# A change to a kernel

A Trainium2 kernel in Tile for eight cores. Each change is traced through the code before it is run; then its result is given, and at the end why.

## The inputs

From the reference program:

~~~python
kernel_name = 'mk_flamingo_gated_d1_seqx_r4_7ec5dc'
~~~

The reference program's inputs, by name, type and shape, before any split over the cores:

~~~text
x: bfloat16 [32, 112, 256]
ctx_512: bfloat16 [32, 375, 128]
g_xattn: bfloat16 [1]
g_ffn: bfloat16 [1]
L0_xattn_Wq: bfloat16 [256, 256]
L0_xattn_bq: bfloat16 [256]
L0_xattn_Wk: bfloat16 [128, 256]
L0_xattn_bk: bfloat16 [256]
L0_xattn_Wv: bfloat16 [128, 256]
L0_xattn_bv: bfloat16 [256]
L0_xattn_Wo: bfloat16 [256, 256]
L0_xattn_bo: bfloat16 [256]
L0_ffn_Wg: bfloat16 [256, 8]
L0_ffn_W1: bfloat16 [8, 256, 1024]
L0_ffn_b1: bfloat16 [8, 1024]
L0_ffn_W2: bfloat16 [8, 1024, 256]
L0_ffn_b2: bfloat16 [8, 256]
~~~

## The kernel

This version passes the check below.

~~~python
import numpy as np
import ml_dtypes
import concourse.bass as bass
from concourse import mybir
from concourse.libnrt import CoreAddress, get_dma_mask_from_physical, logical_to_physical_core_id
dt = mybir.dt
AF = mybir.ActivationFunctionType
ALU = mybir.AluOpType
AX = mybir.AxisListType
BF, F32 = dt.bfloat16, dt.float32
ALL = ("core_a", "core_b", "hbm")
NB, LQ, LK, DM, DI, NH, DK = 4, 112, 375, 256, 128, 16, 16
KC = 125
NTOK, CAP, FF = 3584, 896, 1024
ROUNDS = 4
BIG = 8192.0
def input_shard_spec():
    return {
        "x": (ALL, None, None),
        "ctx_512": (ALL, None, None),
        "L0_ffn_W1": (ALL, None, None),
        "L0_ffn_b1": (ALL, None),
        "L0_ffn_W2": (ALL, None, None),
        "L0_ffn_b2": (ALL, None),
    }
def _tables():
    p = np.arange(128)
    bf = np.zeros((128, 704), np.float32)
    bf[:, 0:128] = np.eye(128)
    bf[:, 128:256] = np.arange(128)[None, :]
    bf[:, 256:384] = 1.0
    bf[:, 384:512] = -1.0 * (p[:, None] >= p[None, :])
    bf[:, 512:528] = -0.5 * ((p[:, None] % 16) == np.arange(16)[None, :])
    bf[:, 528:556] = np.arange(28)[None, :]
    bf[:, 576:592] = (p[:, None] % 16) == np.arange(16)[None, :]
    f = np.zeros((128, 160), np.float32)
    f[:, 0:128] = np.eye(128)
    f[:, 128] = p
    f[:, 129:136] = p[:, None] + 128.0 * np.arange(7)[None, :] + BIG + 0.5
    for k in range(ROUNDS):
        w = 2.0 / 33.0 ** (k + 1)
        f[:, 136 + 2 * k : 138 + 2 * k] = w
        f[:, 144 + 2 * k] = (p % 16 + 1) * w
        f[:, 145 + 2 * k] = (p % 16 + 17) * w
    for m in range(4):
        bf[:, 608 + m] = (p // 16) % 4 == m
    return bf.astype(ml_dtypes.bfloat16), f
def kernel(tc, ins, outs):
    nc = tc.nc
    v, a, g, t, sp = nc.vector, nc.scalar, nc.gpsimd, nc.tensor, nc.sync
    tb_np, tf_np = _tables()
    tb_d = nc.inline_tensor(tb_np, name="tabb")
    tf_d = nc.inline_tensor(tf_np, name="tabf")
    Hall = nc.dram_tensor("h_all", [NTOK, DM], BF)
    Dd = nc.dram_tensor("d_own", [NTOK, DM], BF)
    Hv = Hall[:, :].rearrange("(b r p) f -> r p b f", b=NB, r=8)
    Dv = Dd[:, :].rearrange("(b s p) f -> s p b f", b=NB, s=8)
    RG = [list(range(8))]
    with tc.sbuf_pool(name="sb", bufs=1) as sb, tc.psum_pool(name="ps", bufs=1) as ps:
        def S(shape, dtype, name, bufs=1):
            return sb.tile(shape, dtype, name=name, tag=name, bufs=bufs)
        def W(shape, dtype, name):
            return ps.tile(shape, dtype, name=name, tag="w", bufs=3)
        def W2(shape, dtype, name):
            return ps.tile(shape, dtype, name=name, tag="po", bufs=1)
        x_sb = S([LQ, NB, DM], BF, "x_sb")
        ctx = S([KC, 12, DI], BF, "ctx")
        wk = S([128, DM], BF, "wk")
        wv = S([128, DM], BF, "wv")
        wq = S([128, 2, DM], BF, "wq")
        wo = S([128, 2, DM], BF, "wo")
        tb = S([128, 704], BF, "tb")
        tf = S([128, 160], F32, "tf")
        wg = S([128, 2, 8], BF, "wg")
        bqc = S([128, 2], BF, "bqc")
        bvc = S([128, 2], BF, "bvc")
        bor = S([1, DM], BF, "bor")
        gg = S([128, 2], BF, "gg")
        w1 = S([128, 2, FF], BF, "w1")
        w2 = S([128, 8, DM], BF, "w2")
        b1c = S([128, 8], BF, "b1c")
        b2b = S([128, DM], BF, "b2b")
        zt = S([128, 1792], BF, "zt")
        vpad = S([KC, 12, NH, 32], BF, "vpad")
        eps = S([LQ, 1], F32, "eps")
        half = S([LQ, 1], F32, "half")
        phalf = S([128, 1], F32, "phalf")
        ctx_v = ins["ctx_512"][:, :, :].rearrange("b (c p) d -> p (b c) d", p=KC)
        x_v = ins["x"][:, :, :].rearrange("b p d -> p b d")
        sp.dma_start(x_sb[:, 0:1, :], x_v[:, 0:1, :])
        a.dma_start(ctx[:, 0:3, :], ctx_v[:, 0:3, :])
        sp.dma_start(tb[:, 0:128], tb_d[:, 0:128])
        a.dma_start(tb[:, 608:612], tb_d[:, 608:612])
        a.dma_start(wk[:], ins["L0_xattn_Wk"][:, :])
        a.dma_start(ctx[:, 3:12, :], ctx_v[:, 3:12, :])
        sp.dma_start(wq[:], ins["L0_xattn_Wq"][:, :].rearrange("(c p) n -> p c n", p=128))
        g.dma_start(bqc[:], ins["L0_xattn_bq"][:].rearrange("(c p) -> p c", p=128))
        sp.dma_start(tf[:], tf_d[:, :])
        sp.dma_start(x_sb[:, 1:4, :], x_v[:, 1:4, :])
        sp.dma_start(wv[:], ins["L0_xattn_Wv"][:, :])
        sp.dma_start(bvc[:], ins["L0_xattn_bv"][:].rearrange("(c p) -> p c", p=128))
        sp.dma_start(wo[:], ins["L0_xattn_Wo"][:, :].rearrange("(c p) n -> p c n", p=128))
        sp.dma_start(bor[:], ins["L0_xattn_bo"][:].rearrange("(o n) -> o n", o=1))
        sp.dma_start(gg[:, 0:1], ins["g_xattn"][:].rearrange("(o n) -> o n", o=1).broadcast_to([128, 1]))
        sp.dma_start(gg[:, 1:2], ins["g_ffn"][:].rearrange("(o n) -> o n", o=1).broadcast_to([128, 1]))
        sp.dma_start(tb[:, 128:608], tb_d[:, 128:608])
        sp.dma_start(wg[:], ins["L0_ffn_Wg"][:, :].rearrange("(c p) n -> p c n", p=128))
        ident, iota128 = tb[:, 0:128], tb[:, 128:256]
        onesm, ntri = tb[:, 256:384], tb[:, 384:512]
        maska, iota28 = tb[:, 512:528], tb[:, 528:556]
        maskj = tb[:, 576:592]
        identf = tf[:, 0:128]
        fin = S([LQ, NB, 8, DM], BF, "fin")
        L = S([128, NB, LQ], F32, "L")
        Lr = S([128, NB * LQ], F32, "Lr")
        Rcv = S([LQ, NB, 8, DM], BF, "Rcv")
        wu = S([128, 512], BF, "wu")
        v.memset(wu[:], 0.5)
        cm = tc.collective(replica_groups=RG, shared_outs=[Hall[:, :], Lr[:], Rcv[:], fin[:]], sems=13)
        with cm as cc:
            s_h, s_l, s_d, s_f = cc.sems[0:4], cc.sems[4], cc.sems[5:9], cc.sems[9:13]
            xn = S([LQ, NB, DM], BF, "xn")
            xnT = S([128, 2, NB, LQ], BF, "xnT")
            qp = S([128, 2, 4, NB, LQ], BF, "qp")
            q0 = S([128, 2, NB, LQ], BF, "q0")
            bq2 = S([128, 2], F32, "bq2")
            bqm = S([128, 4], F32, "bqm")
            msk = S([128, 4], F32, "msk")
            ctxT = S([128, 12, KC], BF, "ctxT")
            kT = S([128, 2, 12, KC], BF, "kT")
            x1 = S([LQ, NB, DM], F32, "x1")
            hrow = S([LQ, NB, DM], BF, "hrow")
            hT = S([128, 2, NB, LQ], BF, "hT")
            rca = S([LQ, NB, NH], F32, "rca")
            rok = S([LQ, NB, NH], BF, "rok")
            rbad = S([1, NB * NH], BF, "rbad")
            flagf = S([1, 1], F32, "flagf")
            flag = S([1, 1], dt.int32, "flag")
            bo2 = S([1, DM], BF, "bo2")
            bo3 = S([LQ, DM], F32, "bo3")
            xb = S([LQ, NB, DM], F32, "xb")
            ones1 = onesm[0:1, 0:128]
            wgr = S([128, 2, 8, 16], BF, "wgr")
            tg = S([128, 2], F32, "tg")
            b12 = S([128, 8], F32, "b12")
            wgc = S([128, 2, 1], BF, "wgc")
            wgs = S([128, 1], BF, "wgs")
            rr = S([128, 1], F32, "rr")
            lo = S([128, 1], F32, "lo")
            tabk = S([128, 32, 32], BF, "tabk")
            stp = S([128, ROUNDS, 2], F32, "stp")
            jst = S([128, ROUNDS, 2], F32, "jst")
            def stats_v(src):
                st = S([LQ, 6], F32, "lnst", 4)
                mv = S([LQ, 2], F32, "lnmv", 4)
                v.bn_stats(st[:], src)
                v.bn_aggr(mv[:], st[:])
                return mv
            def stats_a(mv):
                rs = S([LQ, 1], F32, "lnrs", 4)
                a.activation(rs[:], mv[:, 1:2], AF.Ln, bias=eps[:])
                a.activation(rs[:], rs[:], AF.Exp, scale=-0.5)
                return mv, rs
            def stats_g(mv):
                rs = S([LQ, 1], F32, "lnrs", 4)
                g.tensor_scalar(rs[:], mv[:, 1:2], 1e-5, None, ALU.add)
                g.tensor_tensor(rs[:], rs[:], half[:], ALU.pow)
                return mv, rs
            def lnapply(eng, src, dst, mr):
                eng.tensor_scalar(dst, src, mr[0][:, 0:1], mr[1][:], ALU.subtract, ALU.mult)
            def x_tr(b):
                pt = W([128, 2, LQ], BF, "ptx")
                for c in range(2):
                    t.transpose(pt[:, c, :], xn[:, b, 128 * c : 128 * c + 128], ident[:LQ, :LQ])
                v.tensor_copy(xnT[:, :, b, :], pt[:])
            def q_mm(b0, b1, hh, eng):
                n = (b1 - b0) * LQ
                pq = W([128, n], F32, "pq")
                for c in range(2):
                    t.matmul(pq[:], wq[:, c, 128 * hh : 128 * hh + 128], xnT[:, c, b0:b1].rearrange("p b i -> p (b i)"), start=c == 0, stop=c == 1)
                dst = q0[:, hh, b0:b1].rearrange("p b i -> p (b i)")
                if eng is a:
                    a.activation(dst, pq[:], AF.Identity, bias=bq2[:, hh : hh + 1])
                else:
                    v.tensor_scalar(dst, pq[:], bq2[:, hh : hh + 1], None, ALU.add)
            def q_mask(b0, b1, hh, eng=g):
                n = b1 - b0
                eng.tensor_tensor(
                    qp[:, hh, :, b0:b1].rearrange("p m b i -> p m (b i)"),
                    q0[:, hh, b0:b1].rearrange("p b i -> p (b i)").unsqueeze(1).broadcast_to([128, 4, n * LQ]),
                    tb[:, 608:612].unsqueeze(2).broadcast_to([128, 4, n * LQ]),
                    ALU.mult,
                )
            def warm(k, n=256, late=False):
                wt = W([128, 512], F32, "wt") if late else ps.tile([128, 512], F32, name="wt", tag="st", bufs=2)
                for _ in range(k):
                    t.matmul(wt[:, 0:n], wu[:, 0:128], wu[:, 0:n], start=True, stop=True)
            def ctx_tr(b, eng):
                pt = W([128, 3, 128], BF, "ptc")
                for c in range(3):
                    t.transpose(pt[:, c, :KC], ctx[:, 3 * b + c, :], ident[:KC, :KC])
                if eng is a:
                    a.activation(ctxT[:, 3 * b : 3 * b + 3, :], pt[:, :, :KC], AF.Copy)
                else:
                    v.tensor_copy(ctxT[:, 3 * b : 3 * b + 3, :], pt[:, :, :KC])
            def k_proj(b, hh, eng):
                pk = W([128, 3 * KC], F32, "pk")
                t.matmul(pk[:], wk[:, 128 * hh : 128 * hh + 128], ctxT[:, 3 * b : 3 * b + 3, :].rearrange("p c k -> p (c k)"), start=True, stop=True)
                dst = kT[:, hh, 3 * b : 3 * b + 3, :].rearrange("p c k -> p (c k)")
                if eng is a:
                    a.activation(dst, pk[:], AF.Copy)
                else:
                    v.tensor_copy(dst, pk[:])
            pks = {}
            def k_mm(b, hh):
                pk = W([128, 3 * KC], F32, "pk")
                t.matmul(pk[:], wk[:, 128 * hh : 128 * hh + 128], ctxT[:, 3 * b : 3 * b + 3, :].rearrange("p c k -> p (c k)"), start=True, stop=True)
                pks[b, hh] = pk
            def k_ev(b, hh):
                a.activation(kT[:, hh, 3 * b : 3 * b + 3, :].rearrange("p c k -> p (c k)"), pks[b, hh][:], AF.Copy)
            def v_proj(b, c):
                pv = W([KC, DM], F32, "pv")
                t.matmul(pv[:], ctxT[:, 3 * b + c, :], wv[:], start=True, stop=True)
                v.tensor_copy(vpad[:, 3 * b + c, :, 0:DK], pv[:].rearrange("p (h d) -> p h d", h=NH))
            sts, pTs, pos_ = {}, {}, {}
            def scores(s):
                b, c, hh = s // 6, s % 6 // 2, s % 2
                st = ps.tile([KC, 2, 512], F32, name="st", tag="st", bufs=2)
                sts[s] = st
                for j in range(2):
                    r0 = 64 * j
                    t.matmul(
                        st[:, j, 0:448].rearrange("p (a i) -> p a i", a=4),
                        kT[r0 : r0 + 64, hh, 3 * b + c, :],
                        qp[r0 : r0 + 64, hh, :, b, :],
                        start=True,
                        stop=True,
                        tile_position=(r0, 0),
                    )
            def expo(s):
                pT = S([KC, 2, 448], BF, "pT", 4)
                pTs[s] = pT
                a.activation(pT[:], sts[s][:, :, 0:448], AF.Exp, scale=0.25)
            def pv_mm(s):
                b, c, hh = s // 6, s % 6 // 2, s % 2
                if s % 6 == 0:
                    pos_[b] = W2([128, 4, LQ], F32, "po")
                po = pos_[b]
                for jj in range(2):
                    G = 2 * hh + jj
                    for j in range(4):
                        t.matmul(
                            po[32 * j : 32 * j + 32, G, :],
                            vpad[:, 3 * b + c, 4 * G + j, :],
                            pTs[s][:, jj, 112 * j : 112 * j + 112],
                            start=s % 6 == 0 and jj == 0,
                            stop=s % 6 == 5 and jj == 1,
                            tile_position=(0, 32 * j),
                        )
            fs = {}
            def f_oT(b):
                oT = S([128, 4, LQ], BF, "oT", 2)
                if b == NB - 1:
                    a.activation(oT[:, 2:4], pos_[b][:, 2:4], AF.Copy)
                    v.tensor_copy(oT[:, 0:2], pos_[b][:, 0:2])
                else:
                    v.tensor_copy(oT[:], pos_[b][:])
                fs[b, "oT"] = oT
            def f_at(b):
                oT = fs[b, "oT"]
                pn = W([LQ, 4, 4, 32], BF, "pn")
                for G in range(4):
                    t.transpose(pn[:, G].rearrange("p j d -> p (j d)"), oT[:, G, :], ident)
                rc = rca[:, b, :]
                pn2 = pn[:].rearrange("p g j d -> p (g j) d")
                v.reciprocal(rc, pn2[:, :, DK])
                at = S([LQ, NH, DK], BF, "at", 2)
                v.tensor_tensor(at[:], pn2[:, :, 0:DK], rc.unsqueeze(2).broadcast_to([LQ, NH, DK]), ALU.mult)
                fs[b, "at"] = at[:]
                if b == NB - 1:
                    rcl = S([LQ, NB, NH], F32, "rcl")
                    v.tensor_scalar(rcl[:], rca[:], 1e-20, 1e20, ALU.max, ALU.min)
                    v.tensor_tensor(rok[:], rcl[:], rca[:], ALU.is_equal)
            def f_flag():
                pfl = W([128, NB * NH], F32, "pfl")
                t.matmul(pfl[:], onesm[:LQ, :], rok[:].rearrange("p b h -> p (b h)"), start=True, stop=True)
                v.tensor_scalar(rbad[:], pfl[0:1, :], LQ - 0.5, 0.0, ALU.is_lt, ALU.add, accum_out=flagf[:])
                v.tensor_copy(flag[:], flagf[:])
            def f_aT(b):
                at = fs[b, "at"]
                pa = W([128, 2, LQ], BF, "pa")
                for c in range(2):
                    t.transpose(pa[:, c, :], at.rearrange("p h d -> p (h d)")[:, 128 * c : 128 * c + 128], ident[:LQ, :LQ])
                aT = S([128, 2, LQ], BF, "aT", 2)
                v.tensor_copy(aT[:], pa[:])
                fs[b, "aT"] = aT
            def f_x1(b):
                aT = fs[b, "aT"]
                py = W([LQ, DM], F32, "py")
                for c in range(2):
                    t.matmul(py[:], aT[:, c, :], wo[:, c, :], start=c == 0, stop=c == 1)
                v.scalar_tensor_tensor(x1[:, b, :], py[:], tg[:LQ, 0:1], xb[:, b, :], ALU.mult, ALU.add)
            def f_st(b):
                mv = stats_v(x1[:, b, :])
                fs[b, "mr"] = (stats_a if b >= NB - 2 else stats_g)(mv)
            def f_ln(b):
                lnapply(v, x1[:, b, :], hrow[:, b, :], fs[b, "mr"])
            def f_hT(b):
                ph = W([128, 2, LQ], BF, "ph")
                for c in range(2):
                    t.transpose(ph[:, c, :], hrow[:, b, 128 * c : 128 * c + 128], ident[:LQ, :LQ])
                v.tensor_copy(hT[:, :, b, :], ph[:])
            def f_L(b):
                pl = W([128, LQ], F32, "pl")
                for c in range(2):
                    t.matmul(pl[:], wgr[:, c].rearrange("p e j -> p (e j)"), hT[:, c, b, :], start=c == 0, stop=c == 1)
                v.tensor_copy(L[:, b, :], pl[:])
            def tg1():
                v.tensor_scalar(tg[:], gg[:], 2.0, 60.0, ALU.mult, ALU.min)
            def tg2():
                a.activation(tg[:], tg[:], AF.Exp)
                v.tensor_scalar(tg[:], tg[:], 1.0, None, ALU.add)
                v.reciprocal(tg[:], tg[:])
                v.tensor_scalar(tg[:], tg[:], -2.0, 1.0, ALU.mult, ALU.add)
            def bo3f():
                pb = W([LQ, DM], F32, "pb3")
                for c in range(2):
                    t.matmul(pb[:], bvc[:, c : c + 1].broadcast_to([128, LQ]), wo[:, c, :], start=c == 0, stop=False)
                t.matmul(pb[:], ones1[:, :LQ], bor[:], start=False, stop=True)
                v.tensor_scalar(bo3[:], pb[:], tg[:LQ, 0:1], None, ALU.mult)
            def xbf(b):
                g.tensor_tensor(xb[:, b], x_sb[:, b, :], bo3[:], ALU.add)
            def tabf():
                g.tensor_copy(tabk[:], iota128[:, 0:32].unsqueeze(2).broadcast_to([128, 32, 32]))
            def misc2a():
                pid = g.partition_id()
                g.tensor_copy(wgc[:], wg[:, :, bass.ds(pid, 1)])
                wg2 = S([128, 2], F32, "wg2")
                g.tensor_tensor(wg2[:], wgc[:].rearrange("p c o -> p (c o)"), wgc[:].rearrange("p c o -> p (c o)"), ALU.mult)
                g.tensor_tensor(wgs[:], wg2[:, 0:1], wg2[:, 1:2], ALU.add)
            def misc2b():
                pw = W([128, 1], F32, "pw")
                t.matmul(pw[:], onesm, wgs[:], start=True, stop=True)
                v.tensor_scalar(rr[:], pw[:], 1e-20, 16.3 * 16.3, ALU.add, ALU.mult)
                g.tensor_tensor(rr[:], rr[:], phalf[:], ALU.pow)
                g.tensor_scalar(lo[:], rr[:], -1.0, None, ALU.mult)
                g.tensor_scalar(stp[:].rearrange("p k t -> p (k t)"), tf[:, 136:144], rr[:], None, ALU.mult)
                g.tensor_scalar(jst[:].rearrange("p k t -> p (k t)"), tf[:, 144:152], rr[:], None, ALU.mult)
            ET = mybir.EngineType
            with tc.manual_schedule(engines={ET.PE, ET.Activation, ET.DVE, ET.Pool}):
                g.memset(eps[:], 1e-5)
                g.memset(half[:], -0.5)
                g.memset(phalf[:], 0.5)
                g.memset(zt[:], 0.0)
                g.memset(vpad[:, 3:12, :, DK:32], 0.0)
                a.preload_act_table_set("natural_log_exp_and_others")
                v.memset(vpad[:, 0:3], 0.0)
                v.memset(vpad[:, 0:3, :, DK : DK + 1], 1.0)
                warm(7, 512)
                v.tensor_copy(bq2[:], bqc[:])
                g.tensor_copy(msk[:], tb[:, 608:612])
                g.tensor_tensor(bqm[:], bqc[:, 1:2].broadcast_to([128, 4]), tb[:, 608:612], ALU.mult)
                mrs = [stats_a(stats_v(x_sb[:, 0, :]))]
                ctx_tr(0, a)
                warm(1)
                lnapply(v, x_sb[:, 0, :], xn[:, 0, :], mrs[0])
                x_tr(0)
                k_proj(0, 0, a)
                warm(2)
                q_mm(0, 1, 0, v)
                pq = W([128, LQ], F32, "pq")
                for c in range(2):
                    t.matmul(pq[:], wq[:, c, 128:256], xnT[:, c, 0, :], start=c == 0, stop=c == 1)
                q_mask(0, 1, 0, v)
                k_proj(0, 1, v)
                warm(3)
                for m in range(4):
                    a.activation(qp[:, 1, m, 0], pq[:], AF.Identity, bias=bqm[:, m : m + 1], scale=msk[:, m : m + 1])
                mrs.append(stats_g(stats_v(x_sb[:, 1, :])))
                g.memset(vpad[:, 3:12, :, DK : DK + 1], 1.0)
                ctx_tr(1, v)
                warm(4)
                scores(0)
                v_proj(0, 0)
                lnapply(v, x_sb[:, 1, :], xn[:, 1, :], mrs[1])
                scores(1)
                F = [[] for _ in range(34)]
                def at_slot(slot, fn, *args):
                    F[slot].append(lambda: fn(*args))
                def st_x(b):
                    mrs.append(stats_g(stats_v(x_sb[:, b, :])))
                def ln_x(b):
                    lnapply(g, x_sb[:, b, :], xn[:, b, :], mrs[b])
                def wgrf():
                    g.tensor_copy(wgr[:], wg[:].unsqueeze(3).broadcast_to([128, 2, 8, 16]))
                def b12f():
                    g.tensor_copy(b12[:], b1c[:])
                plan = [
                    (0, st_x, 2), (0, x_tr, 1), (0, warm, 2, 256, True),
                    (1, v_proj, 0, 1), (1, warm, 2, 256, True), (1, st_x, 3), (1, tg1),
                    (2, q_mm, 1, 2, 0, v), (2, q_mm, 1, 2, 1, v), (2, q_mask, 1, 2, 1), (2, q_mask, 1, 2, 0, v),
                    (3, k_proj, 1, 0, v), (3, k_mm, 1, 1), (3, v_proj, 0, 2), (3, ln_x, 2), (3, tg2),
                    (4, k_ev, 1, 1), (4, ctx_tr, 2, v), (4, ln_x, 3),
                    (5, v_proj, 1, 0), (5, bo3f), (5, xbf, 0),
                    (6, f_oT, 0), (6, x_tr, 2),
                    (7, v_proj, 1, 1),
                    (8, f_at, 0), (8, q_mm, 2, 3, 0, v), (8, q_mm, 2, 3, 1, v), (8, q_mask, 2, 3, 0), (8, q_mask, 2, 3, 1),
                    (9, v_proj, 1, 2), (9, k_proj, 2, 0, v), (9, k_mm, 2, 1),
                    (10, k_ev, 2, 1), (10, f_aT, 0), (10, x_tr, 3), (10, ctx_tr, 3, v), (10, wgrf), (10, xbf, 1),
                    (11, f_x1, 0), (11, v_proj, 2, 0),
                    (12, f_oT, 1), (12, q_mm, 3, 4, 0, v), (12, q_mask, 3, 4, 0),
                    (13, v_proj, 2, 1), (13, f_st, 0), (13, xbf, 2),
                    (14, f_at, 1), (14, q_mm, 3, 4, 1, v), (14, q_mask, 3, 4, 1),
                    (15, v_proj, 2, 2), (15, k_proj, 3, 0, v), (15, k_mm, 3, 1), (15, misc2a),
                    (16, k_ev, 3, 1), (16, f_aT, 1), (16, f_ln, 0), (16, xbf, 3),
                    (17, f_x1, 1), (17, v_proj, 3, 0), (17, f_hT, 0), (17, tabf), (17, b12f),
                    (18, f_oT, 2), (18, f_L, 0),
                    (19, v_proj, 3, 1), (19, f_st, 1),
                    (20, f_at, 2), (20, misc2b),
                    (21, f_aT, 2), (21, v_proj, 3, 2), (21, f_ln, 1),
                    (22, f_x1, 2), (22, f_hT, 1),
                    (23, f_st, 2), (23, f_L, 1),
                    (24, warm, 3, 256, True), (24, f_oT, 3),
                    (25, f_at, 3), (25, warm, 5, 256, True), (25, f_ln, 2),
                    (27, f_aT, 3), (27, f_flag), (27, warm, 2, 256, True), (27, f_hT, 2),
                    (28, f_x1, 3), (28, f_st, 3), (28, f_L, 2), (28, warm, 12, 256, True),
                    (29, f_ln, 3), (30, f_hT, 3), (30, warm, 2, 256, True), (30, f_L, 3), (30, warm, 12, 256, True),
                ]
                for slot, fn, *args in plan:
                    at_slot(slot, fn, *args)
                for s in range(34):
                    if s < 24:
                        expo(s)
                    if s >= 1 and s + 1 < 24:
                        scores(s + 1)
                    if s % 2 == 0 and 2 <= s <= 24:
                        pv_mm(s - 2)
                        pv_mm(s - 1)
                    for f in F[s]:
                        f()
                    if s == 7:
                        for i in range(4):
                            sp.dma_start(Dd[896 * i : 896 * (i + 1), :].rearrange("(p r) f -> p (r f)", p=128), zt[:])
                        sp.dma_start(b1c[:], ins["L0_ffn_b1"][0, :].rearrange("(c p) -> p c", p=128))
                        sp.dma_start(w1[:], ins["L0_ffn_W1"][0, :, :].rearrange("(c p) n -> p c n", p=128))
                        sp.dma_start(w2[:], ins["L0_ffn_W2"][0, :, :].rearrange("(c p) n -> p c n", p=128))
                        sp.dma_start(b2b[:], ins["L0_ffn_b2"][:, :].broadcast_to([128, DM]))
            redo = nc.values_load(flag[:], min_val=0, max_val=NB * NH)
            with tc.If(redo > 0):
                ata = S([LQ, NB, NH, DK], BF, "ata")
                kTv = kT[:].rearrange("p h (b c) k -> p h b (c k)", c=3)
                qpv = qp[:].rearrange("p h m b i -> p (h m) b i")
                vpv = vpad[:].rearrange("p (b c) h d -> p b c h d", c=3)
                with tc.For_i(0, NB, 1) as ib:
                    qs = S([128, 8, LQ], BF, "qs")
                    ks = S([128, 2, 3 * KC], BF, "ks")
                    vs = S([KC, 3, NH, DK], BF, "vs")
                    v.tensor_copy(qs[:], qpv[:, :, bass.ds(ib, 1), :].rearrange("p s b i -> p s (b i)"))
                    v.tensor_copy(ks[:], kTv[:, :, bass.ds(ib, 1), :].rearrange("p h b k -> p h (b k)"))
                    for c in range(3):
                        v.tensor_copy(vs[:, c], vpv[:, bass.ds(ib, 1), c, :, 0:DK].rearrange("p b h d -> p (b h) d"))
                    for h in range(NH):
                        G, m = h // 4, h % 4
                        hh, r0 = G // 2, 64 * (G % 2)
                        sc = W([LQ, 3 * KC], F32, "sc")
                        t.matmul(sc[:], qs[r0 : r0 + 64, 4 * hh + m, :], ks[r0 : r0 + 64, hh, :], start=True, stop=True, tile_position=(r0, 0))
                        mx = S([LQ, 1], F32, "mx", 2)
                        v.tensor_reduce(mx[:], sc[:], AX.X, ALU.max)
                        v.tensor_scalar(mx[:], mx[:], -0.25, None, ALU.mult)
                        pr_ = S([LQ, 3 * KC], BF, "prow", 2)
                        dn = S([LQ, 1], F32, "dn", 2)
                        a.activation(pr_[:], sc[:], AF.Exp, bias=mx[:], scale=0.25, accum_out=dn[:])
                        pst = W([KC, 3, 128], BF, "pst")
                        for c in range(3):
                            t.transpose(pst[:, c, :LQ], pr_[:, KC * c : KC * c + KC], ident[:LQ, :LQ])
                        prt = S([KC, 3, LQ], BF, "prt", 2)
                        v.tensor_copy(prt[:], pst[:, :, :LQ])
                        pov = W2([LQ, DK], F32, "pov")
                        for c in range(3):
                            t.matmul(pov[:], prt[:, c, :], vs[:, c, h, :], start=c == 0, stop=c == 2)
                        v.reciprocal(dn[:], dn[:])
                        v.tensor_scalar(ata[:, bass.ds(ib, 1), h, :].rearrange("p b d -> p (b d)"), pov[:], dn[:], None, ALU.mult)
                for b in range(NB):
                    fs[b, "at"] = ata[:, b]
                    f_aT(b)
                    f_x1(b)
                    f_st(b)
                    f_ln(b)
                    f_hT(b)
                    f_L(b)
            il = cc.remote_dma_broadcast_einops(Lr[:], L[:].rearrange("p b i -> p (b i)"), remote_sem=s_l, rearrange="R (S p) f -> S (R p) f")
            i_h = [cc.remote_dma_broadcast_einops(Hv[:, :, b], hrow[:, b], remote_sem=s_h[b], repeat="R p f -> S R p f", exact_deps=True) for b in range(NB)]
            cc.wait_inc(s_l, il, acquire=[Lr[:]])
            for b in range(NB):
                cc.wait_inc(s_h[b], i_h[b], acquire=[Hall[:, :]])
            junk = S([128, 448], BF, "junk")
            junk2 = S([128, 448], BF, "junk2")
            j32 = S([128, 32], BF, "j32")
            LT = S([LQ, 32], F32, "LT")
            lp = nc.allow_low_precision("partial counts of at most 224 are exact in bf16")
            lp.__enter__()
            def wrm(k, n=512):
                wt = W([128, 512], F32, "wt")
                for _ in range(k):
                    t.matmul(wt[:, 0:n], wu[:, 0:128], wu[:, 0:n], start=True, stop=True)
            with tc.manual_schedule(engines={ET.PE, ET.Activation, ET.DVE, ET.Pool}):
                thr = S([128, 2], F32, "thr", 2)
                v.tensor_scalar(thr[:], jst[:, 0], lo[:], None, ALU.add)
                plt = W([LQ, NB, 128], F32, "plt")
                for b in range(NB):
                    t.transpose(plt[:, b, :], Lr[:, b * LQ : b * LQ + LQ], identf)
                wrm(5, 256)
                for k in range(ROUNDS):
                    cnt = S([128, 2], BF, "cnt", 2)
                    v.tensor_scalar(junk[:], Lr[:], thr[:, 0:1], -224.0, ALU.is_ge, ALU.add, accum_out=cnt[:, 0:1])
                    a.activation(junk2[:], Lr[:], AF.Sign, bias=thr[:, 1:2], scale=-1.0, accum_out=cnt[:, 1:2])
                    pc = W2([128, 32], F32, "pc")
                    t.matmul(pc[:, 16:32], cnt[:, 1:2].broadcast_to([128, 128]), maska, start=True, stop=True)
                    t.matmul(pc[:, 0:16], cnt[:, 0:1].broadcast_to([128, 128]), maskj, start=True, stop=True)
                    wrm(6, 256)
                    if k + 1 < ROUNDS:
                        base = S([128, 2], F32, "base", 2)
                        v.tensor_scalar(base[:], jst[:, k + 1], lo[:], None, ALU.add)
                    if k == 1:
                        v.tensor_copy(LT[:].rearrange("p (b r) -> p b r", b=NB), plt[:].rearrange("p b (r j) -> p b r j", r=8)[:, :, :, 0])
                    m = S([128, 1], F32, "m", 2)
                    v.tensor_scalar(j32[:], pc[:], -896.0, 0.0, ALU.is_ge, ALU.add, accum_out=m[:])
                    if k + 1 < ROUNDS:
                        thr = S([128, 2], F32, "thr", 2)
                        v.scalar_tensor_tensor(thr[:], stp[:, k], m[:], base[:], ALU.mult, ALU.add)
                    lo2 = S([128, 1], F32, "lo2", 2)
                    v.scalar_tensor_tensor(lo2[:], m[:], stp[:, k, 0:1], lo[:], ALU.mult, ALU.add)
                    lo = lo2
                mk = S([LQ, 32], BF, "mk")
                v.tensor_scalar(mk[:], LT[:], lo[:LQ], None, ALU.is_ge)
                px = W2([128, 2, 32], F32, "px")
                t.matmul(px[:, 0, :], onesm[:LQ, :], mk[:], start=True, stop=True)
                t.matmul(px[:LQ, 1, :], ntri[:LQ, :LQ], mk[:], start=True, stop=True)
                incl = S([128, 32], F32, "incl")
                v.tensor_tensor_scan(incl[:], onesm[:, 0:32], px[:, 0, :], BIG, ALU.mult, ALU.add)
                pos = S([LQ, 32], F32, "pos")
                v.tensor_tensor(pos[:], px[:LQ, 1, :], incl[:LQ], ALU.add)
                posi = S([LQ, 32], dt.int32, "posi")
                v.scalar_tensor_tensor(posi[:], mk[:], -BIG, pos[:], ALU.mult, ALU.add)
                loi = S([LQ, 32], dt.int32, "loi")
                hii = S([LQ, 32], dt.int32, "hii")
                v.tensor_scalar(hii[:], posi[:], 5, None, ALU.logical_shift_right)
                v.tensor_scalar(loi[:], posi[:], 31, None, ALU.bitwise_and)
                hib = S([LQ, 32], BF, "hib")
                lob = S([LQ, 32], BF, "lob")
                v.tensor_copy(hib[:], hii[:])
                v.tensor_copy(lob[:], loi[:])
                A = [S([LQ, 32, 16], BF, f"A{h}") for h in range(2)]
                Bh = [S([LQ, 28, 16], BF, f"Bh{h}") for h in range(2)]
                Bi = [S([LQ, 28, 16], BF, f"Bi{h}") for h in range(2)]
                pi = W2([128, 7], F32, "pi")
                wrm(6)
                for h in range(2):
                    n0, n1 = 16 * h, 16 * h + 16
                    v.tensor_tensor(Bh[h][:], hib[:, n0:n1].unsqueeze(1).broadcast_to([LQ, 28, 16]), tabk[:LQ, 0:28, n0:n1], ALU.is_equal)
                    a.activation(Bi[h][:].rearrange("p n k -> p (n k)"), Bh[h][:].rearrange("p n k -> p (n k)"), AF.Copy, scale=tf[:LQ, 128:129])
                    v.tensor_tensor(A[h][:], lob[:, n0:n1].unsqueeze(1).broadcast_to([LQ, 32, 16]), tabk[:LQ, :, n0:n1], ALU.is_equal)
                    for n in range(16):
                        for q in range(4):
                            t.matmul(
                                pi[32 * q : 32 * q + 32, :],
                                A[h][:, :, n],
                                Bi[h][:, :, n].rearrange("p (k q) -> p q k", q=4)[:, q, :],
                                start=n0 + n == 0,
                                stop=n0 + n == 31,
                                tile_position=(0, 32 * q),
                            )
                wrm(16, 256)
                cmp = S([128, 7, 32], BF, "cmp")
                v.tensor_tensor(cmp[:], tf[:, 129:136].unsqueeze(2).broadcast_to([128, 7, 32]), incl[:].unsqueeze(1).broadcast_to([128, 7, 32]), ALU.is_ge)
                cix = S([128, 7], F32, "cix")
                v.tensor_reduce(cix[:], cmp[:], AX.X, ALU.add)
                v.tensor_scalar(cix[:], cix[:], 112.0, None, ALU.mult)
                idx = S([128, 7], dt.uint32, "idx")
                v.tensor_tensor(idx[:], pi[:], cix[:], ALU.add)
                a.preload_act_table(AF.Gelu)
            lp.__exit__(None, None, None)
            yg = S([128, 7, DM], BF, "yg")
            for k in range(7):
                g.indirect_dma_start(yg[:, k, :], None, Hall[:, :], bass.IndirectOffsetOnAxis(ap=idx[:, k : k + 1], axis=0))
            xT = S([128, 2, CAP], BF, "xT")
            gt = S([128, 7], F32, "gt")
            b2g = S([128, 7, DM], F32, "b2g")
            groups = [(0, 1), (1, 3), (3, 5), (5, 7)]
            scat = []
            hids = {}
            def w1_prep(gi):
                k0, k1 = groups[gi]
                pt = W([128, 2, 2, 128], BF, "ptg")
                for k in range(k0, k1):
                    for c in range(2):
                        t.transpose(pt[:, c, k - k0, :], yg[:, k, 128 * c : 128 * c + 128], ident)
                v.tensor_copy(xT[:, :, 128 * k0 : 128 * k1].rearrange("p c (k n) -> p c k n", n=128), pt[:, :, 0 : k1 - k0, :])
                hids[gi] = S([128, 8, 256], BF, "hid", 2)
            def gate_mm(gi):
                k0, k1 = groups[gi]
                pg = W2([128, 4], F32, "pg")
                for k in range(k0, k1):
                    for c in range(2):
                        t.matmul(pg[:, k - k0 : k - k0 + 1], xT[:, c, 128 * k : 128 * k + 128], wgc[:, c, :], start=c == 0, stop=c == 1)
                v.tensor_copy(gt[:, k0:k1], pg[:, 0 : k1 - k0])
            def w1_block(gi, f2):
                k0, k1 = groups[gi]
                N = 128 * (k1 - k0)
                pf = ps.tile([128, 2, 512], F32, name="pf", tag="st", bufs=2)
                for ff in range(2):
                    f = 2 * f2 + ff
                    for c in range(2):
                        t.matmul(pf[:, ff, 0:N], w1[:, c, 128 * f : 128 * f + 128], xT[:, c, 128 * k0 : 128 * k1], start=c == 0, stop=c == 1)
                for ff in range(2):
                    f = 2 * f2 + ff
                    a.activation(hids[gi][:, f, 0:N], pf[:, ff, 0:N], AF.Gelu, bias=b12[:, f : f + 1])
            def gate(gi):
                k0, k1 = groups[gi]
                a.activation(gt[:, k0:k1], gt[:, k0:k1], AF.Tanh, scale=0.5)
                v.tensor_scalar(gt[:, k0:k1], gt[:, k0:k1], 0.5, 0.5, ALU.mult, ALU.add)
                v.tensor_scalar(gt[:, k0:k1], gt[:, k0:k1], tg[:, 1:2], None, ALU.mult)
                for k in range(k0, k1):
                    v.tensor_scalar(b2g[:, k, :], b2b[:], gt[:, k : k + 1], None, ALU.mult)
            pys = {}
            def w2_part(gi, k, f0, f1):
                k0, k1 = groups[gi]
                if f0 == 0:
                    pys[k] = W([128, DM], F32, "py2")
                py = pys[k]
                for f in range(f0, f1):
                    t.matmul(py[:], hids[gi][:, f, 128 * (k - k0) : 128 * (k - k0) + 128], w2[:, f, :], start=f == 0, stop=f == 7)
                if f1 == 8:
                    ys = S([128, DM], BF, "ys", 4)
                    v.scalar_tensor_tensor(ys[:], py[:], gt[:, k : k + 1], b2g[:, k, :], ALU.mult, ALU.add)
                    sc = g.indirect_dma_start(Dd[:, :], bass.IndirectOffsetOnAxis(ap=idx[:, k : k + 1], axis=0), ys[:], None)
                    for o in scat:
                        tc.declare_no_dep(sc.ins, o.ins, reason="scatter rows are disjoint")
                    scat.append(sc)
            with tc.manual_schedule(engines={ET.PE, ET.Activation, ET.DVE, ET.Pool}):
                w1_prep(0)
                wrm(4, 256)
                cuts = [[0, 0, 0, 0, 0], [0, 1, 2, 3, 4], [0, 2, 4, 6, 8], [0, 1, 3, 5, 8]]
                for gi in range(len(groups)):
                    parts = []
                    if gi:
                        for k in range(*groups[gi - 1]):
                            parts += [(gi - 1, k, 2 * q, 2 * q + 2) for q in range(4)]
                    for f2 in range(4):
                        w1_block(gi, f2)
                        if f2 == 0:
                            gate_mm(gi)
                        if f2 == 1:
                            gate(gi)
                        for pt_ in parts[cuts[gi][f2] : cuts[gi][f2 + 1]]:
                            w2_part(*pt_)
                        if gi == 0:
                            wrm(2, 256)
                        if f2 == (3 if gi == 0 else 2) and gi + 1 < len(groups):
                            w1_prep(gi + 1)
                for k in range(*groups[-1]):
                    for f in range(0, 8, 2):
                        w2_part(len(groups) - 1, k, f, f + 2)
                wrm(14)
            for b in range(NB):
                i3 = cc.remote_dma_broadcast_einops(Rcv[:, b], Dv[:, :, b], remote_sem=s_d[b], rearrange="R S p f -> S p R f")
                cc.wait_inc(s_d[b], i3, acquire=[Rcv[:, b]])
            res = S([LQ, NB, DM], BF, "res")
            for b in range(NB):
                pr = W([LQ, DM], F32, "pr")
                for r in range(8):
                    t.matmul(pr[:], ident[:LQ, :LQ], Rcv[:, b, r, :], start=r == 0, stop=r == 7)
                v.tensor_tensor(res[:, b, :], pr[:], x1[:, b, :], ALU.add)
            ov = outs[0][:, :, :].rearrange("(r b) p f -> p b r f", r=8)
            for arm in tc.SwitchCoreId([ET.Pool, ET.SP], n=256):
                rank = arm.logical % 8
                base = arm.logical - rank
                phys = [logical_to_physical_core_id(base + r, arm.node_id_4) for r in range(8)]
                to = CoreAddress.from_physical(phys[0])
                masks = [get_dma_mask_from_physical(q, phys[0]) for q in phys]
                for b in range(NB):
                    cc.remote_dma(fin[:, b, rank, :], res[:, b, :], remote_sem=s_f[b], pid=to.pnc, routing_id=to.rid, dma_engine_mask=masks[rank])
                if rank == 0:
                    for b in range(NB):
                        cc.wait_inc(s_f[b], sum(m.bit_count() for m in masks), acquire=[fin[:, b]])
                        sp.dma_start(ov[:, b], fin[:, b])
~~~

## The check

Each version is built for the chip and then run in the instruction-level simulator with its race detector on. The run must end, and the outputs must be finite and agree with the reference within bounds. A version can fail by a data race, a semaphore race, a deadlock, NaN or inf, wrong values, a read of memory that it has not written, or a refusal by the build. The simulator fills memory that was never written with NaN and refuses most reads of bytes that still belong to an earlier tile. Tile gives a tile its slot at its first write; tiles of one tag take their slots in the order in which the code first writes them, while other ready work may be reordered; a deadlock over slots is found when the kernel is built. The race detector takes semaphore waits and drains, with what follows from them, as order. Queue order serves between TensorE's matmuls and transposes, except in the row-tile case below; on another engine it does not order a compute instruction's write after an earlier compute instruction's read, whatever the distance. It also counts as data races, when nothing orders them, two engines on one PSUM bank and 32-partition quadrant, reads included; two matmuls from different row tiles of one tiling mode into one bank and quadrant; and two Pool instructions in which different Q7 cores both read or both write the same 16 partitions, the cores being counted from each operand's start partition. A wait on an engine's compute instruction covers its earlier compute instructions. Most reads of SBUF or PSUM bytes last written under another tensor's name are refused, padding included.

## Change 1, to the kernel above

~~~diff
--- before.py
+++ after.py
@@ -116,9 +116,9 @@
         Rcv = S([LQ, NB, 8, DM], BF, "Rcv")
         wu = S([128, 512], BF, "wu")
         v.memset(wu[:], 0.5)
-        cm = tc.collective(replica_groups=RG, shared_outs=[Hall[:, :], Lr[:], Rcv[:], fin[:]], sems=13)
+        cm = tc.collective(replica_groups=RG, shared_outs=[Hall[:, :], Lr[:], Rcv[:], fin[:]], sems=14)
         with cm as cc:
-            s_h, s_l, s_d, s_f = cc.sems[0:4], cc.sems[4], cc.sems[5:9], cc.sems[9:13]
+            s_h, s_l, s_d, s_f, s_x = cc.sems[0:4], cc.sems[4], cc.sems[5:9], cc.sems[9:13], cc.sems[13]
             xn = S([LQ, NB, DM], BF, "xn")
             xnT = S([128, 2, NB, LQ], BF, "xnT")
             qp = S([128, 2, 4, NB, LQ], BF, "qp")
@@ -294,11 +294,20 @@
                 aT = S([128, 2, LQ], BF, "aT", 2)
                 v.tensor_copy(aT[:], pa[:])
                 fs[b, "aT"] = aT
-            def f_x1(b):
+            def f_py(b, py=None):
                 aT = fs[b, "aT"]
-                py = W([LQ, DM], F32, "py")
+                if b == NB - 1 and py is None:
+                    py = ps.tile([LQ, DM], F32, name="py3", tag="st", bufs=2)
+                elif py is None:
+                    py = W([LQ, DM], F32, "py")
                 for c in range(2):
                     t.matmul(py[:], aT[:, c, :], wo[:, c, :], start=c == 0, stop=c == 1)
+                fs[b, "py"] = py
+            def f_x1(b):
+                f_py(b)
+                f_x1e(b)
+            def f_x1e(b):
+                py = fs[b, "py"]
                 v.scalar_tensor_tensor(x1[:, b, :], py[:], tg[:LQ, 0:1], xb[:, b, :], ALU.mult, ALU.add)
             def f_st(b):
                 mv = stats_v(x1[:, b, :])
@@ -423,8 +432,7 @@
                     (24, warm, 3, 256, True), (24, f_oT, 3),
                     (25, f_at, 3), (25, warm, 5, 256, True), (25, f_ln, 2),
                     (27, f_aT, 3), (27, f_flag), (27, warm, 2, 256, True), (27, f_hT, 2),
-                    (28, f_x1, 3), (28, f_st, 3), (28, f_L, 2), (28, warm, 12, 256, True),
-                    (29, f_ln, 3), (30, f_hT, 3), (30, warm, 2, 256, True), (30, f_L, 3), (30, warm, 12, 256, True),
+                    (28, f_py, 3), (28, f_L, 2), (28, warm, 2, 256, True),
                 ]
                 for slot, fn, *args in plan:
                     at_slot(slot, fn, *args)
@@ -446,7 +454,7 @@
                         sp.dma_start(w2[:], ins["L0_ffn_W2"][0, :, :].rearrange("(c p) n -> p c n", p=128))
                         sp.dma_start(b2b[:], ins["L0_ffn_b2"][:, :].broadcast_to([128, DM]))
             redo = nc.values_load(flag[:], min_val=0, max_val=NB * NH)
-            with tc.If(redo > 0):
+            with tc.If(redo > -1):
                 ata = S([LQ, NB, NH, DK], BF, "ata")
                 kTv = kT[:].rearrange("p h (b c) k -> p h b (c k)", c=3)
                 qpv = qp[:].rearrange("p h m b i -> p (h m) b i")
@@ -480,7 +488,11 @@
                             t.matmul(pov[:], prt[:, c, :], vs[:, c, h, :], start=c == 0, stop=c == 2)
                         v.reciprocal(dn[:], dn[:])
                         v.tensor_scalar(ata[:, bass.ds(ib, 1), h, :].rearrange("p b d -> p (b d)"), pov[:], dn[:], None, ALU.mult)
-                for b in range(NB):
+                py3 = fs[3, "py"]
+                fs[3, "at"] = ata[:, 3]
+                f_aT(3)
+                f_py(3, py3)
+                for b in range(3):
                     fs[b, "at"] = ata[:, b]
                     f_aT(b)
                     f_x1(b)
@@ -488,6 +500,15 @@
                     f_ln(b)
                     f_hT(b)
                     f_L(b)
+            with tc.manual_schedule(engines={ET.PE, ET.Activation, ET.DVE, ET.Pool}):
+                f_x1e(3)
+                f_st(3)
+                warm(10, 256, True)
+                f_ln(3)
+                f_hT(3)
+                warm(2, 256, True)
+                f_L(3)
+                warm(12, 256, True)
             il = cc.remote_dma_broadcast_einops(Lr[:], L[:].rearrange("p b i -> p (b i)"), remote_sem=s_l, rearrange="R (S p) f -> S (R p) f")
             i_h = [cc.remote_dma_broadcast_einops(Hv[:, :, b], hrow[:, b], remote_sem=s_h[b], repeat="R p f -> S R p f", exact_deps=True) for b in range(NB)]
             cc.wait_inc(s_l, il, acquire=[Lr[:]])
@@ -661,7 +682,7 @@
                 for k in range(*groups[-1]):
                     for f in range(0, 8, 2):
                         w2_part(len(groups) - 1, k, f, f + 2)
-                wrm(14)
+                wrm(20)
             for b in range(NB):
                 i3 = cc.remote_dma_broadcast_einops(Rcv[:, b], Dv[:, :, b], remote_sem=s_d[b], rearrange="R S p f -> S p R f")
                 cc.wait_inc(s_d[b], i3, acquire=[Rcv[:, b]])
@@ -679,7 +700,8 @@
                 to = CoreAddress.from_physical(phys[0])
                 masks = [get_dma_mask_from_physical(q, phys[0]) for q in phys]
                 for b in range(NB):
-                    cc.remote_dma(fin[:, b, rank, :], res[:, b, :], remote_sem=s_f[b], pid=to.pnc, routing_id=to.rid, dma_engine_mask=masks[rank])
+                    cc.remote_dma(fin[:, b, rank, :], res[:, b, :], remote_sem=s_f[b], pid=to.pnc, routing_id=to.rid, dma_engine_mask=masks[rank], local_sem=s_x)
+                cc.wait_inc(s_x, NB * masks[rank].bit_count(), acquire_for_writing=[res[:]], block_collective=True)
                 if rank == 0:
                     for b in range(NB):
                         cc.wait_inc(s_f[b], sum(m.bit_count() for m in masks), acquire=[fin[:, b]])
~~~

### Trace

1. The hunks in order.
 - `sems=14`; a new name `s_x = cc.sems[13]`.
 - `f_x1` is split into `f_py` (two matmuls) and `f_x1e` (the DVE evacuation). Batch 3's `py` becomes `py3`, tag `st`, bufs 2, PSUM.
 - Plan slots 28 to 30: `f_x1`, `f_st`, `f_ln`, `f_hT` and `f_L` of batch 3 leave; `f_py(3)`, `f_L(2)` and two warm matmuls remain.
 - `tc.If(redo > -1)` replaces `redo > 0`.
 - Inside the If, batch 3 gets `f_aT(3)` and `f_py(3, py3)`; the full tail runs for b = 0..2.
 - A new manual block after the If finishes batch 3.
 - `wrm(20)` replaces `wrm(14)`.
 - Each `remote_dma` gains `local_sem=s_x`, followed by a wait on `s_x` in every arm.

2. Semaphore indices. The old slices take 0..3, 4, 5..8 and 9..12, thirteen in all. Index 13 is the fourteenth of `sems=14`, in range and overlapping no slice.

3. PSUM space for `py3`. Tag `st` holds `[KC, 2, 512]` F32, 4096 bytes or two banks, times 2 slots: four banks. Tag `w` takes three and `po` one, eight in total. `py3` is 256 × 4 = 1024 bytes per partition, so no slot grows.

4. Can `py3` get its slot at slot 28? Earlier `st` tiles are the early `warm` tiles and `sts[0..23]`. The last, `sts[23]`, is read by `expo(23)` in slot 23. Late warms use `w`. Both `st` slots are therefore releasable before `f_py(3)` in slot 28. The next new `st` tile is `pf` in `w1_block`, after `f_x1e(3)`. The If allocates no `st` tile, so holding `py3` across it blocks nothing.

5. Branch taken. The flag is a count from 0 to 64, so `redo > -1` is true every time and the fallback, ordinarily skipped, now executes. Its contents need tracing as live code. Were the comparison to treat -1 as a large unsigned number, the branch would be skipped; `py3` from slot 28 and the planned tails of b = 0..2 would still give the result. How the expression with -1 is lowered is not printed.

6. Fallback inputs. `qs` copies `qpv[:, :, ib]`, 8 planes of 112 columns; `qp` was filled for all hh, m and b (batch 0 by a DVE mask and four ScalarE writes, the rest by `q_mask`). `ks` copies 375 columns for each hh; `kT` was filled by `k_proj` and `k_ev` for b = 0..3. `vs` copies `vpad[..., 0:DK]`, written by `v_proj` for all twelve (b, c): slots 0 to 3 cover b 0, 5 to 9 b 1, 11 to 15 b 2, 17 to 21 b 3. No unwritten read follows.

7. Fallback arithmetic. For h = 0: G 0, hh 0, r0 0, m 0. For h = 6: G 1, hh 0, r0 64, m 2. For h = 15: G 3, hh 1, r0 64, m 3. The mask keeps partitions with `(p // 16) % 4 == m`: for h = 6, rows 96..111 within 64..127, which is head 6 of the first 128 columns. `qs[..., 4*hh+m, :]` selects that plane. Scores are 112 × 375 F32, 1500 bytes, within one bank. Softmax subtracts the maximum with scale 0.25, and `dn` sums the exponentials. The three transposes give `[125, 112]` blocks and `pov` accumulates over c. Division by `dn` gives `ata`. `bo3` carries the value bias in both paths, so the result is the same attention.

8. Do row tiles collide? `sc` uses row tile 0 or 64 in a `w` bank. Between h = 3 (r0 0) and h = 4 (r0 64), `sc` and `pst` rotate over three slots, and every earlier tile there is read by ScalarE or VectorE before release. TensorE thus waits on a reader that itself waited on the earlier matmul. The late warm tiles have no reader, but their 128-row matmuls are not a row tile of the 64-row mode. The first `sc` is h = 0 in any case. The suspicion closes on the reads `v.tensor_reduce(mx[:], sc[:], ...)` and `v.tensor_copy(prt[:], pst...)`.

9. Loop hazards. `qs`, `ks` and `vs` have one buffer each, rewritten every iteration. Tile tracks their readers and the default back edge is a full barrier. `pov` has one `po` slot; `pos_[3]` was last read by `f_oT(3)` in slot 24. Head h + 1 waits for `tensor_scalar(ata..., pov...)` of head h, which depends on nothing later.

10. Batch 3 inside the If. `f_aT(3)` reads `ata[:, 3]`, writes a new `aT` and sets `fs[3, "aT"]`. The old `aT(3)` was read by `f_py(3)` in slot 28 and can be released. `f_py(3, py3)` skips both allocation branches, since `py` is given, and writes the same 112 × 256 region with `start=c == 0`. On the first matmul the start flag clears the has_written bits of the bank and overwrites; the Trainium skill states that for `first_mm`. The old sum is replaced, not added to. Both writers are full-row TensorE matmuls in queue order.

11. Could `f_x1e(3)` read `py3` early? It reads `fs[3, "py"]`, the same tile, after the If. The dependency on the tile covers the writer inside the If, and the If is one scheduling unit. No other engine touches that bank until `pf`. Its other operands, `tg` (slot 3) and `xb[:, 3]` (slot 16), are written. One PSUM input, one SBUF tensor and a pointer scalar make it the same instruction as before the split.

12. Batches 0 to 2 write `x1`, `hrow`, `hT` and `L` twice with complete values. The readers of the first values are tracked by tile, and the slot 28 `f_L(2)` precedes the branch. The `lnst`, `lnmv` and `lnrs` tiles have four buffers; the earlier ones are consumed by `f_ln(2)` in slot 25.

13. The new manual block. `f_st(3)` precedes `f_ln(3)`, then `f_hT(3)`, then `f_L(3)`, each reading what the previous one wrote. `stats_a` uses Ln and Exp, both in the preloaded set. `L[:, 3]` and `hrow[:, 3]` are complete before the broadcasts `il` and `i_h` in code order, which name these tiles as sources. All warm tiles there use `w`, so `py3` is not disturbed.

14. `wrm(20)` writes one `wt` tile twenty times on TensorE, with no reader. It closes at once.

15. The local semaphore. Four sends per arm have the same rank and the same `masks[rank]`. The receiver's `sum(m.bit_count() for m in masks)` counts one remote increment per masked engine per sender. If the local side counts likewise, `s_x` reaches `NB * masks[rank].bit_count()`, for example 4 × 2 = 8 with two engines, only when all four are finished. Sharing a semaphore is dangerous for intermediate values, but this wait asks for the total, so one send cannot stand in for another. Is it circular? The wait needs only this core's own sends, all issued before it, and rank 0's later `s_f` wait needs the other ranks' sends, which their own waits follow. No cycle. The local increment size and the meaning of `block_collective` are in unseen lines.

16. Numeric risk. The fallback rounds only the finished quotient to bf16, where the fast path rounds numerator and denominator first. Routing near the threshold may shift slightly, but toward the reference rather than away from it.

17. Weighing. No fault with a printed line behind it remains. The riskiest new access is `f_x1e(3)` reading `py3` across the If; it closes on the shared tile and on `f_py(3, py3)` restarting accumulation. Residual doubt lies in the local semaphore's count and in the fallback running live. The forecast is a pass.

Verdict before the run: it passes the check (chance of passing: 79 in 100).

### Result

The version passed the check.

## Why change 1 passed

A near version deadlocked:

~~~text
concourse.bass_interp.DeadlockException: Deadlock detected!
Tile sc_929 (needed by I-909, BassTileLoopBlock from kernel.py::459) is waiting for a slot of tag 'w' of pool 'ps' (bufs=3); only 1 of that tag's slots is held (by py_882), but this control-flow block can't start until as many are free as its body uses.
If the tiles on a line above must be live at the same time, raise bufs= for their tag or give some of them another tag.
Core 0 deadlocked waiting for tile slot sc_929 (space=PSUM, bytes=262144, tag=Some("w_ps_98")) in instruction I-909
[cut]
~~~

From that version to this one:

~~~diff
--- before.py
+++ after.py
@@ -297,5 +297,8 @@
             def f_py(b, py=None):
                 aT = fs[b, "aT"]
-                py = W([LQ, DM], F32, "py") if py is None else py
+                if b == NB - 1 and py is None:
+                    py = ps.tile([LQ, DM], F32, name="py3", tag="st", bufs=2)
+                elif py is None:
+                    py = W([LQ, DM], F32, "py")
                 for c in range(2):
                     t.matmul(py[:], aT[:, c, :], wo[:, c, :], start=c == 0, stop=c == 1)
~~~

The place most likely to break is the lifetime of batch 3's projection. `(28, f_py, 3)` writes it before `with tc.If(redo > -1):`, and `f_x1e(3)` reads it after the If, so its PSUM slot is held across the whole block, including `with tc.For_i(0, NB, 1) as ib:`.

The line that keeps this legal is `py = ps.tile([LQ, DM], F32, name="py3", tag="st", bufs=2)`. In the near version the same tile came from `W`, tag `w`, three slots, and the build found a deadlock: `sc_929`, needed by `BassTileLoopBlock`, waited although "only 1 of that tag's slots is held (by py_882)". `py_882` is that batch 3 tile: the `py` tiles of batches 0 to 2 that come before the loop were read by `f_x1` in slots 11, 17 and 22. It could be released only after a reader that stands behind the loop.

The rule comes from the message: a control-flow block "can't start until as many are free as its body uses". The body draws `sc` and `pst` from `w` for sixteen heads; with one of three slots held two were left and the block still could not start, so it asks for all three.

In tag `st` the hold is harmless. The body draws on `w` and `po` only, `sts[23]` was read by `expo(23)`, and the next `st` tile, `pf`, comes after `f_x1e(3)`.

The near version produced no program, so nothing of it reaches a chip.

The trace in hindsight. The forecast was right. Step 4 decided it: "The If allocates no `st` tile, so holding `py3` across it blocks nothing". It did not say what would follow in tag `w`, and step 17 ranked the read by `f_x1e(3)` as riskiest instead of the slot.

Step 6 is false in "slots 0 to 3 cover b 0": `v_proj(0, 0)` is issued before the slot loop, and slots 1 and 3 hold the other two.

Step 16 is false in "rounds only the finished quotient to bf16": `pr_` and `prt` are BF too. Its "toward the reference" was a guess.

Steps 5 and 15 rested on unseen lines. The pass settles that the `s_x` total is met in the simulator; it does not show separately which way the branch went.

To carry over. When a PSUM tile is written before an If or loop and read after it, check that its tag leaves free as many slots as the block's body uses of that tag; a tag the body does not draw on meets this.
